# A change to a kernel

A Trainium2 kernel in raw Bass. Each change is traced through the code before it is run; then its result is given, and at the end why.

## The inputs

The reference program's inputs, by name, type and shape:

~~~text
L0_attn_inputs: float32 [4, 1024, 256]
L0_attn_attn_mask: bool [256, 256]
L0_attn_Wq: float32 [256, 256]
L0_attn_bq: float32 [256]
L0_attn_Wk: float32 [256, 256]
L0_attn_bk: float32 [256]
L0_attn_Wv: float32 [256, 256]
L0_attn_bv: float32 [256]
L0_attn_Wo: float32 [256, 256]
L0_attn_bo: float32 [256]
L0_attn_ln1_g: float32 [256]
L0_attn_ln1_b: float32 [256]
L0_attn_W1: float32 [256, 1024]
L0_attn_b1: float32 [1024]
L0_attn_W2: float32 [1024, 256]
L0_attn_b2: float32 [256]
L0_attn_ln2_g: float32 [256]
L0_attn_ln2_b: float32 [256]
L0_ffn_router_w: float32 [8, 256]
L0_ffn_expert_fc: float32 [8, 256, 1024]
L0_ffn_expert_proj: float32 [8, 256, 1024]
~~~

## The kernel

This version passes the check below. Parts that the changes do not touch are left out, as marked.

~~~python
from contextlib import ExitStack
import concourse.bass as bass
from concourse import mybir
ALU = mybir.AluOpType
ACT = mybir.ActivationFunctionType
F32 = mybir.dt.float32
I32 = mybir.dt.int32
AX_X, AX_XY = mybir.AxisListType.X, mybir.AxisListType.XY
P = 128
B, L, D = 4, 1024, 256
TOK = B * L
H, DH = 16, 16
F = 1024
E, HD = 8, 1024
EPS_FLOW, EPS_LN = 1e-6, 1e-5
KT = D // P
T = 512
NC = T // P
G = TOK // T
GPB = L // T
NT = TOK // P
FT = F // P
HPT = P // DH
ROW = D + 4
SLOTS = NT + E - 1
FE = HD // P
UNDER_FFN = 3
NO_TOKEN = 1 << 20
class Event:
    def __init__(self, sem, per):
        self.sem, self.per = sem, per
    def wait(self, eng, g, k):
        value = g * self.per + k
        if not isinstance(value, int) or value > 0:
            eng.wait_ge(self.sem, value)
EVENTS = {
# ... lines 37 to 41 left out
    "hg": NC, "h1": NC, "h1b": NC,
    "h1t": 2, "h1tc": 2, "w1": FT, "gelu": FT, "w2": FT, "r2": NC, "bs2": NC, "ba2": NC, "ve2": NC, "rs2": NC,
    "n2": NC, "lg2": NC, "l2": NC, "r3": NC, "bs3": NC, "ba3": NC, "ve3": NC, "rs3": NC, "xn": NC, "xr": NC,
    "xrt": NC, "xrtc": NC, "lgm": NC, "lg": NC,
}
SCHEDULE = [
    ("a_proj", 0), ("b_turn", 0), ("b_ffn", 0), ("a_dots1", 0), ("b_ffn", 1), ("a_share1", 0), ("b_ffn", 2),
    ("b_ffn", 3), ("a_dots2", 0), ("b_ffn", 4), ("a_comp", 0), ("a_share2", 0), ("b_ffn", 5), ("a_pairs", 0),
    ("b_ffn", 6), ("a_mix", 0), ("b_ffn", 7), ("a_pairs", 1), ("b_ffn", 8), ("b_tail", 0), ("a_mix", 1),
    ("b_tail", 1), ("a_pairs", 2), ("b_route", 0), ("b_tail", 2), ("a_mix", 2), ("b_logit", 0), ("b_route", 1),
    ("b_tail", 3), ("a_pairs", 3), ("b_logit", 1), ("b_route", 2), ("b_tail", 4), ("a_mix", 3), ("b_logit", 2),
    ("b_route", 3), ("b_logit", 3),
]
def all_groups(eng, steps):
    def beside(ga, half, gb):
        for name, i in SCHEDULE:
            if name in steps:
                if name[0] == "a" and ga is not None:
                    steps[name](ga, half, i)
                if name[0] == "b" and gb is not None:
                    steps[name](gb, 1 - half, i)
    beside(0, 0, None)
    beside(1, 1, 0)
    with eng.Fori(1, G // 2) as i:
        beside(i * 2, 0, i * 2 - 1)
        beside(i * 2 + 1, 1, i * 2)
    beside(None, 0, G - 1)
def build(nc, x_d, xT_d, wqkvo_d, bq_d, bk_d, bv_d, bo_d, g1_d, be1_d, w1_d, b1_d, w2_d, b2_d, g2_d, be2_d,
          rw_d, fc_d, pj_d, out_d):
    ctx = ExitStack()
    with ctx:
        def sb(name, shape, dt=F32, stack=ctx):
            return stack.enter_context(nc.sbuf_tensor(name, shape, dt))
        def sem(name):
            return ctx.enter_context(nc.semaphore(name))
        ident = sb("ident", [P, P])
        upto = sb("upto", [P, P])
        before = sb("before", [P, P])
        ones = sb("ones", [P, P])
        xr = sb("xr", [P, NT, ROW])
        logits = sb("logits", [P, NT, E])
        minus_half = sb("minus_half", [P, 1])
        early, early_i = sb("early", [P, E]), sb("early_i", [P, E], I32)
        tile_at, tile_at_i = sb("tile_at", [P, SLOTS]), sb("tile_at_i", [P, SLOTS], I32)
        part1 = ExitStack()
        def s1(name, shape, dt=F32):
            return sb(name, shape, dt, part1)
        w1 = s1("w1s", [P, KT, F])
        w2 = s1("w2s", [P, FT, D])
        rw = s1("rw", [P, KT, E])
# ... lines 92 to 95 left out
        h1b = s1("h1b", [P, 2, NC, D])
        h1T = s1("h1T", [P, KT, T])
        hT = s1("hT", [P, 2, T])
        r2, n2, lg2, l2, r3, xn = (s1(n, [P, 2, D]) for n in ("r2", "n2", "lg2", "l2", "r3", "xn"))
# ... lines 100 to 102 left out
        xrT = s1("xrT", [P, KT, P])
        empty = s1("empty", [P, ROW])
# ... lines 105 to 116 left out
        xT = s1("xT", [P, 2, KT, T])
# ... lines 118 to 140 left out
        def s2(name, shape, dt=F32):
            return sb(name, shape, dt, part2)
        xs = s2("xs", [P, 3, ROW])
# ... lines 144 to 147 left out
        res, y = s2("res", [P, 3, D]), s2("y", [P, 3, D])
        mst, mmv = s2("mst", [P, 3, 6]), s2("mmv", [P, 3, 2])
        mvare, mrstd = s2("mvare", [P, 3, 1]), s2("mrstd", [P, 3, 1])
        best, first = s2("best", [P, NT]), s2("first", [P, NT])
        hit, key, onehot = (s2(n, [P, NT, E]) for n in ("hit", "key", "onehot"))
        total, upto_tile = s2("total", [P, NT, E]), s2("upto_tile", [P, NT, E])
        count_i, filled = s2("count_i", [P, E], I32), s2("filled", [P, E])
        end, begin_at = s2("end", [P, E]), s2("begin_at", [P, E])
        place = s2("place", [P, NT, E])
        place_own, slot_f = s2("place_own", [P, NT, E]), s2("slot_f", [P, NT])
        slot = s2("slot", [P, NT], I32)
        passed, expert_f = s2("passed", [P, SLOTS, E]), s2("expert_f", [P, SLOTS])
        expert = s2("expert", [P, SLOTS], I32)
        fc = s2("fc", [P, 3, KT, HD])
        pj = s2("pj", [P, E, FE, D])
        part2.close()
        bank = [ctx.enter_context(nc.psum_tensor(f"bank{n}", [P, 512], F32)) for n in range(8)]
        pa, ps0, ps1, pm, pc, pb, po0, po1 = bank
        SUMS, CARRY = 0, 128
        BANK4 = [pa, ps0, ps1, pm]
        PAIR4 = [ps0, ps1, pa, pc]
        xs_d = nc.dram_tensor("routed_rows", [SLOTS * P, ROW], F32, kind="Internal").ap()
        ev = {name: Event(sem(name), per) for name, per in EVENTS.items()}
        S = {name: ev[name].sem for name in ev}
        weights_in, tables_in = sem("weights_in"), sem("tables_in")
        xT_in, x_in = [sem("xT_in0"), sem("xT_in1")], [sem("x_in0"), sem("x_in1")]
# ... lines 174 to 176 left out
        cleared = sem("cleared")
        experts_in = [sem(f"expert{e}_in") for e in range(E)]
        fc_in = [sem(f"fc_in{n}") for n in range(3)]
        scattered, gone = sem("scattered"), sem("gone")
        rt = sem("routing_step")
        sums_up = sem("sums_up")
        xs_in = [sem(f"xs_in{n}") for n in range(3)]
        y_out = [sem(f"y_out{n}") for n in range(3)]
        M = {name: Event(sem("m_" + name), per) for name, per in {
# ... lines 186 to 188 left out
        def apart(eng):
            eng.sem_inc(apart_sem, 1)
        def chunk(c):
            return slice(c * P, (c + 1) * P)
        def row(g, c):
            if isinstance(g, int):
                return xr[:, g * NC + c, 0:D]
            return xr[:, bass.ds(g * NC + c, 1), 0:D].rearrange("p a d -> p (a d)")
        def values(c, n):
            return vpad[:, c:c + n].rearrange("p c j (e k) -> p c (j e) k", e=2)[:, :, :, 0:DH]
        def diag(c):
            return vpad[:, c].rearrange("p j (e k) -> p j e k", e=2)[:, :, :, 0:DH]
        @block.sync
        def _(sp):
# ... lines 203 to 205 left out
            def load_xT(g, half):
                if not isinstance(g, int):
                    ev["proj"].wait(sp, g - 2, 6)
                sp.dma_start(xT[:, half], xT_d[:, :, g * T:g * T + T] if isinstance(g, int) else
                             xT_d[:, :, bass.ds(g * T, T)]).then_inc(xT_in[half], 16)
            def load_x(g, half):
                if not isinstance(g, int):
                    ev["r3"].wait(sp, g - 2, NC)
                src = x_d[:, g * NC:g * NC + NC] if isinstance(g, int) else x_d[:, bass.ds(g * NC, NC)]
                sp.dma_start(x[:, half], src).then_inc(x_in[half], 16)
# ... lines 216 to 222 left out
            sp.dma_start(w2[:], w2_d.rearrange("(k p) n -> p k n", p=P)).then_inc(tables_in, 16)
            sp.dma_start(rw[:], rw_d.rearrange("(k p) n -> p k n", p=P)).then_inc(tables_in, 16)
            load_xT(1, 1)
            load_x(1, 1)
            sp.wait_ge(cleared, 1)
            for a in range(3):
                n = SLOTS // 3
                sp.dma_start(xs_d.rearrange("(s p) r -> p s r", p=P)[:, a * n:a * n + n, :],
                             empty[:].unsqueeze(1).broadcast_to([P, n, ROW])).then_inc(gone, 16)
            with sp.Fori(1, G // 2) as i:
                for half in range(2):
                    load_xT(i * 2 + half, half)
                    load_x(i * 2 + half, half)
            def load_expert(e):
                sp.dma_start(pj[:, e], pj_d[e].rearrange("(k p) n -> p k n", p=P)).then_inc(experts_in[e], 16)
            ev["h1"].wait(sp, G - 1, NC)
            for e in range(UNDER_FFN, E):
                load_expert(e)
            for name in ("h1b", "l2", "xr", "lg"):
                ev[name].wait(sp, G - 1, NC)
            for e in range(UNDER_FFN):
                load_expert(e)
# ... lines 245 to 253 left out
            def load_rows(t, s):
                j = t * 3 + s
                if not isinstance(t, int):
                    M["res"].wait(sp, j - 3, 1)
                    apart(sp)
                src = xs_d[j * P:j * P + P, :] if isinstance(j, int) else xs_d[bass.ds(j * P, P), :]
                sp.dma_start(xs[:, s], src).then_inc(xs_in[s], 16)
            sp.wait_ge(rt, R_DONE)
            for s in range(3):
                load_up(0, s)
            sp.wait_ge(scattered, 16 * NT)
            for s in range(3):
                load_rows(0, s)
            with sp.Fori(1, SLOTS // 3) as t:
# ... lines 268 to 273 left out
        def _(pe):
            pe.wait_ge(weights_in, 16 * 4)
            pe.wait_ge(masks_done, 1)
            pe.wait_ge(vector_ready, TABLES)
            wq, wk, wv, wo = (wqkvo[:, n] for n in range(4))
            def project(g, half, _):
                pe.wait_ge(xT_in[half], (g - half) * 8 + 16)
                for n, w in enumerate((wq, wq, wk, wk)):
                    m = n % 2
                    if n == 0:
                        ev["r1"].wait(pe, g - 1, NC)
                    if n == 1:
                        ev["sttmp"].wait(pe, g - 1, NC)
                    if n == 2:
                        ev["sm"].wait(pe, g - 1, 4 * NC)
                    if n == 3:
                        ev["xatc"].wait(pe, g - 1, NC)
                    for k in range(KT):
                        last = nc.tensor.matmul(BANK4[n][:], w[:, k, chunk(m)], xT[:, half, k, :],
                                                start=(k == 0), stop=(k == KT - 1))
                    last.then_inc(S["proj"], 1)
                for n in range(2):
                    ev["sig"].wait(pe, g, n + 1)
                    for c in range(2):
                        for k in range(KT):
                            last = nc.tensor.matmul(BANK4[n][:, c * D:c * D + D], xT[:, half, k, chunk(2 * n + c)],
                                                    wv[:, k, :], start=(k == 0), stop=(k == KT - 1))
                    last.then_inc(S["proj"], 1)
            def dots(g, ready, done):
                ev[ready].wait(pe, g, 2)
                for c in range(NC):
# ... lines 305 to 399 left out
            def ffn(g, half, f):
# ... lines 401 to 409 left out
                if f > 0:
                    ev["gelu"].wait(pe, g, f)
                    if f == 1:
                        ev["r2"].wait(pe, g - 1, NC)
                        ev["lg"].wait(pe, g - 1, NC)
                    for c in range(NC):
                        last = nc.tensor.matmul((po0, po1)[c // 2][:, (c % 2) * D:(c % 2) * D + D],
                                                hT[:, (f - 1) % 2, chunk(c)], w2[:, f - 1, :],
# ... lines 418 to 428 left out
            def logit(g, half, c):
                ev["xrtc"].wait(pe, g, c + 1)
                ev["r2"].wait(pe, g, 2)
                ev["lg"].wait(pe, g, c)
                for m in range(KT):
                    last = nc.tensor.matmul(po0[:, 0:E], xrT[:, m, :],
                                            rw[:, m, :], start=(m == 0), stop=(m == KT - 1))
                last.then_inc(S["lgm"], 1)
            pe.wait_ge(tables_in, 16 * 10)
            all_groups(pe, {"a_proj": project, "a_dots1": dots1, "a_share1": share1, "a_dots2": dots2,
                            "a_comp": comp_carry, "a_share2": share2, "a_pairs": pairs, "a_mix": mix,
                            "b_turn": turn, "b_ffn": ffn, "b_route": route, "b_logit": logit})
            pe.wait_ge(rt, R_ONEHOT)
            flat = onehot[:].rearrange("p t e -> p (t e)")
            nc.tensor.matmul(pa[:, 0:NT * E], before[:], flat, start=True, stop=True)
            nc.tensor.matmul(ps0[:, 0:NT * E], ones[:], flat, start=True, stop=True).then_inc(sums_up, 1)
            h_bank, x_bank, o_bank = (ps0, ps1), pa, pb
            def turn_rows(t, s):
                j = t * 3 + s
                pe.wait_ge(xs_in[s], t * 16 + 16)
                M["xsT"].wait(pe, j - 1, 1)
                for m in range(KT):
                    last = nc.tensor.transpose(x_bank[:, chunk(m)], xs[:, s, chunk(m)], ident[:])
                last.then_inc(M["turned"].sem, 1)
# ... lines 453 to 471 left out
                    last = nc.tensor.matmul(o_bank[:, 0:D], actT[:, s, f, :], pj[:, bass.ds(own, 1), f, :].rearrange("p a n -> p (a n)"),
                                            start=(f == 0), stop=(f == FE - 1))
                last.then_inc(M["down"].sem, 1)
            pe.wait_ge(rt, R_DONE)
            for e in range(E):
                pe.wait_ge(experts_in[e], 16)
            turn_rows(0, 0)
# ... lines 479 to 496 left out
        def _(act):
            act.wait_ge(weights_in, 16 * 4)
            act.wait_ge(tables_in, 16 * 10)
            def squash(g, half, _):
                for n in range(4):
                    ev["proj"].wait(act, g, n + 1)
                    dst, bias, m = (qT, bq, n) if n < 2 else (kT, bk, n - 2)
                    nc.scalar.activation(dst[:, m, :], BANK4[n][:], ACT.Sigmoid, bias=bias[:, m:m + 1])\
                        .then_inc(S["sig"], 1)
# ... lines 506 to 540 left out
                    .then_inc(S["gelu"], 1)
            def take_row(g, half, c):
                ev["xn"].wait(act, g, c + 1)
                nc.scalar.activation(row(g, c), xn[:, c % 2], ACT.Copy).then_inc(S["xr"], 1)
                ev["xrt"].wait(act, g, c + 1)
                ev["lgm"].wait(act, g, c)
                nc.scalar.activation(xrT[:].rearrange("p a b -> p (a b)"), pb[:, 0:D], ACT.Copy)\
                    .then_inc(S["xrtc"], 1)
            all_groups(act, {"a_proj": squash, "a_dots2": exps,
                             "a_share2": split_q, "a_pairs": take_k, "a_mix": take_x, "b_turn": take_h, "b_ffn": gelu,
                             "b_route": take_row})
# ... lines 552 to 569 left out
        def _(pool):
            made = [0]
            def make(ins):
                made[0] += 1
                ins.then_inc(masks, 1)
                pool.wait_ge(masks, made[0])
# ... lines 576 to 613 left out
            make(nc.gpsimd.memset(total_ex[:], 0.0))
            make(nc.gpsimd.iota(early_i[:], [[1, E]], base=-E, channel_multiplier=0))
            make(nc.gpsimd.tensor_copy(early[:], early_i[:]))
            make(nc.gpsimd.iota(tile_at_i[:], [[P, SLOTS]], base=0, channel_multiplier=0))
            make(nc.gpsimd.tensor_copy(tile_at[:], tile_at_i[:]))
            make(nc.gpsimd.memset(vpad[:], 0.0))
            pool.sem_inc(masks_done, 1)
            make(nc.gpsimd.iota(xr[:].bitcast(I32)[:, :, D:ROW], [[P, NT], [0, ROW - D]], base=0,
                                channel_multiplier=1))
            make(nc.gpsimd.memset(empty[:, 0:D], 0.0))
            make(nc.gpsimd.memset(empty[:].bitcast(I32)[:, D:ROW], NO_TOKEN))
            pool.sem_inc(cleared, 1)
            pool.wait_ge(tables_in, 16 * 10)
            def add_bo(g, half, _):
                pool.wait_ge(x_in[half], (g - half) * 8 + 16)
                ev["r1"].wait(pool, g - 1, NC)
                nc.gpsimd.tensor_tensor(xb[:], x[:, half], bo[:].unsqueeze(1).broadcast_to([P, NC, D]), ALU.add)\
                    .then_inc(S["xb"], 1)
# ... lines 632 to 643 left out
                nc.gpsimd.tensor_tensor(h1b[:, half, c], h1[:, half, c], b2[:], ALU.add).then_inc(S["h1b"], 1)
# ... lines 645 to 656 left out
                nc.gpsimd.tensor_tensor(l2[:, c % 2], lg2[:, c % 2], be2[:], ALU.add).then_inc(S["l2"], 1)
# ... lines 658 to 661 left out
                    apart(pool)
                    nc.gpsimd.tensor_scalar(qm[:, 1, m], cc[:, 0, m], parity[:, 1:2], None, ALU.mult)\
                        .then_inc(S["qm1"], 1)
            all_groups(pool, {"a_proj": add_bo, "a_share2": split_q, "a_mix": norm1, "b_tail": norm2})
            pool.wait_ge(rt, R_DONE)
            pool.wait_ge(gone, 16 * 3)
            for t in range(NT):
                nc.gpsimd.indirect_dma_start(
                    out=xs_d, out_offset=bass.IndirectOffsetOnAxis(ap=slot[:, t:t + 1], axis=0),
                    in_=xr[:, t, :], in_offset=None).then_inc(scattered, 16)
            def store(t, s):
                M["vare"].wait(pool, t * 3 + s, 1)
                nc.gpsimd.tensor_tensor(mrstd[:, s], mvare[:, s], minus_half[:], ALU.pow).then_inc(M["rstd"].sem, 1)
                M["y"].wait(pool, t * 3 + s, 1)
# ... lines 676 to 683 left out
        def _(dve):
            dve.wait_ge(masks_done, 1)
            made = [0]
            def make(ins):
                made[0] += 1
                ins.then_inc(vector_ready, 1)
                dve.wait_ge(vector_ready, made[0])
# ... lines 691 to 712 left out
            def dot(w, other, done):
                flat = cc[:, w].rearrange("p m t -> p (m t)")
                nc.vector.scalar_tensor_tensor(flat, other[:].rearrange("p m t -> p (m t)"), EPS_FLOW, flat,
                                               ALU.add, ALU.mult).then_inc(S[done], 1)
            def begin(g, half, _):
                ev["sig"].wait(dve, g, 4)
                ev["upd"].wait(dve, g - 1, NC)
                for w in range(2):
                    for m in range(KT):
                        scan(cc[:, w, m], (kT, qT)[w][:, m], EPS_FLOW if half == 0 else
                             carry1[:, 2 * w + m:2 * w + m + 1], "scan1")
                ev["scan1"].wait(dve, g, 4)
                nc.vector.tensor_copy(carry1[:].unsqueeze(2), cc[:, :, :, T - 1:T].rearrange("p w m t -> p (w m) t"))\
                    .then_inc(S["carry1"], 1)
                ev["carry1"].wait(dve, g, 1)
                dot(0, qT, "dot1")
                dot(1, kT, "dot1")
                for n in range(2):
                    ev["proj"].wait(dve, g, 5 + n)
                    nc.vector.tensor_tensor(values(2 * n, 2), BANK4[n][:].rearrange("p (c h d) -> p c h d", c=2, d=DH),
                                            bv[:].rearrange("p (h d) -> p h d", d=DH).unsqueeze(1).broadcast_to(
                                                [P, 2, H, DH]), ALU.add).then_inc(S["v"], 1)
# ... lines 735 to 821 left out
            def tail(g, half, c):
# ... lines 823 to 830 left out
                if c > 0:
# ... lines 832 to 836 left out
                    ev["xr"].wait(dve, g, d - 1)
                    ev["xrt"].wait(dve, g, d - 1)
                    norm(g, d + 1, 2, r3[:, d % 2], xn[:, d % 2], d, "xn")
            def take_logits(g, half, c):
                ev["lgm"].wait(dve, g, c + 1)
                at = logits[:, g * NC + c, :] if isinstance(g, int) else logits[:, bass.ds(g * NC + c, 1), :]\
                    .rearrange("p a e -> p (a e)")
                nc.vector.tensor_copy(at, po0[:, 0:E])\
                    .then_inc(S["lg"], 1)
            all_groups(dve, {"a_proj": begin, "a_dots1": share1, "a_share1": scaled, "a_dots2": conserve,
                             "a_comp": scale_q, "a_share2": scaled_q, "a_pairs": pairs, "a_mix": mix,
                             "b_tail": tail, "b_logit": take_logits})
            steps = [0]
            def step(ins):
                steps[0] += 1
                ins.then_inc(rt, 1)
                dve.wait_ge(rt, steps[0])
            def over_e(tile):
                return tile[:].unsqueeze(2).broadcast_to([P, NT, E])
            def over_t(tile):
                return tile[:].unsqueeze(1).broadcast_to([P, NT, E])
            ev["lg"].wait(dve, G - 1, NC)
            ev["lgm"].wait(dve, G - 1, NC)
            step(nc.vector.tensor_reduce(best[:], logits[:], AX_X, ALU.max))
            step(nc.vector.tensor_tensor(hit[:], logits[:], over_e(best), ALU.is_equal))
            step(nc.vector.tensor_tensor(key[:], hit[:], over_t(early), ALU.mult))
            step(nc.vector.tensor_reduce(first[:], key[:], AX_X, ALU.min))
            step(nc.vector.tensor_tensor(onehot[:], over_t(early), over_e(first), ALU.is_equal))
            assert steps[0] == R_ONEHOT
            dve.wait_ge(sums_up, 1)
            step(nc.vector.tensor_copy(total[:].rearrange("p t e -> p (t e)"), ps0[:, 0:NT * E]))
            for e in range(E):
                step(nc.vector.tensor_tensor_scan(upto_tile[:, :, e], ones[:, 0:NT], total[:, :, e], 0.0,
                                                  ALU.mult, ALU.add))
            step(nc.vector.tensor_scalar(count_i[:], upto_tile[:, NT - 1, :], float(P - 1), None, ALU.add))
            step(nc.vector.tensor_scalar(count_i[:], count_i[:], 7, 7, ALU.arith_shift_right,
                                         ALU.logical_shift_left))
            step(nc.vector.tensor_copy(filled[:], count_i[:]))
            step(nc.vector.tensor_tensor_scan(end[:], ones[:, 0:E], filled[:], 0.0, ALU.mult, ALU.add))
            step(nc.vector.tensor_tensor(begin_at[:], end[:], filled[:], ALU.subtract))
            step(nc.vector.tensor_tensor(place[:], upto_tile[:], total[:], ALU.subtract))
            step(nc.vector.tensor_tensor(place[:], place[:], over_t(begin_at), ALU.add))
            step(nc.vector.tensor_tensor(place[:], pa[:, 0:NT * E].rearrange("p (t e) -> p t e", e=E), place[:],
                                         ALU.add))
            step(nc.vector.tensor_tensor(place_own[:], place[:], onehot[:], ALU.mult))
            step(nc.vector.tensor_reduce(slot_f[:], place_own[:], AX_X, ALU.add))
            step(nc.vector.tensor_copy(slot[:], slot_f[:]))
            step(nc.vector.tensor_tensor(passed[:], tile_at[:].unsqueeze(2).broadcast_to([P, SLOTS, E]),
                                         end[:].unsqueeze(1).broadcast_to([P, SLOTS, E]), ALU.is_ge))
            step(nc.vector.tensor_reduce(expert_f[:], passed[:], AX_X, ALU.add))
            step(nc.vector.tensor_scalar(expert[:], expert_f[:], float(E - 1), None, ALU.min))
            assert steps[0] == R_DONE
            def square(t, s):
                j = t * 3 + s
                for n, src in enumerate((ps0, ps1)):
                    M["relu"].wait(dve, j, n + 1)
                    M["down"].wait(dve, j - 3, 1)
                    nc.vector.tensor_tensor(actT[:, s, 4 * n:4 * n + 4, :].rearrange("p f t -> p (f t)"), src[:],
                                            relu[:, n], ALU.mult).then_inc(M["act"].sem, 1)
            def finish(t, s):
                j = t * 3 + s
                M["down"].wait(dve, j, 1)
                dve.wait_ge(xs_in[s], t * 16 + 16)
                if not isinstance(t, int) or t > 0:
                    dve.wait_ge(y_out[s], t * 16)
                    apart(dve)
                nc.vector.tensor_copy(token[:, s:s + 1], xs[:, s, D:D + 1].bitcast(I32)).then_inc(M["token"].sem, 1)
                nc.vector.tensor_tensor(res[:, s], pb[:, 0:D], xs[:, s, 0:D], ALU.add).then_inc(M["res"].sem, 1)
                M["res"].wait(dve, j, 1)
                nc.vector.bn_stats(mst[:, s], res[:, s]).then_inc(M["stats"].sem, 1)
                M["stats"].wait(dve, j, 1)
                apart(dve)
                nc.vector.bn_aggr(mmv[:, s], mst[:, s]).then_inc(M["aggr"].sem, 1)
                M["aggr"].wait(dve, j, 1)
                nc.vector.tensor_scalar(mvare[:, s], mmv[:, s, 1:2], EPS_LN, None, ALU.add)\
                    .then_inc(M["vare"].sem, 1)
                M["rstd"].wait(dve, j, 1)
                nc.vector.tensor_scalar(y[:, s], res[:, s], mmv[:, s, 0:1], mrstd[:, s], ALU.subtract, ALU.mult)\
                    .then_inc(M["y"].sem, 1)
# ... lines 916 to 924 left out
                    finish(t, s)
            finish(SLOTS // 3 - 1, 2)
TABLES = 3 + 4 + 1 + 2 * 5
R_ONEHOT = 5
R_DONE = R_ONEHOT + 1 + E + 11 + 3
_INS = ["x", "xT", "wqkvo", "bq", "bk", "bv", "bo", "g1", "be1", "w1", "b1", "w2", "b2", "g2", "be2", "rw", "fc", "pj"]
def kernel(**inputs):
    import numpy as np
# ... lines 933 to 936 left out
    def columns(vector):
        return vector.reshape(-1, P).T
# ... lines 939 to 952 left out
    args = [nc.dram_tensor(n, arrays[n].shape, mybir.dt.from_np(arrays[n].dtype), kind="ExternalInput").ap()
            for n in arrays]
    out = nc.dram_tensor("out_rows", [TOK, D], F32, kind="ExternalOutput").ap()
# ... lines 956 to 959 left out
~~~

## The check

Each version is built for the chip and then run in the instruction-level simulator with its race detector on. The run must end, and the outputs must be finite and agree with the reference within bounds. A version can fail by a data race, a semaphore race, a deadlock, NaN or inf, wrong values, a read of memory that it has not written, or a refusal by the build. The simulator fills memory that was never written with NaN and refuses most reads of bytes that still belong to an earlier tile. The race detector takes semaphore waits and drains, with what follows from them, as order. Queue order serves between TensorE's matmuls and transposes, except in the row-tile case below; on another engine it does not order a compute instruction's write after an earlier compute instruction's read, whatever the distance. It also counts as data races, when nothing orders them, two engines on one PSUM bank and 32-partition quadrant, reads included; two matmuls from different row tiles of one tiling mode into one bank and quadrant; and two Pool instructions in which different Q7 cores both read or both write the same 16 partitions, the cores being counted from each operand's start partition. A wait on an engine's compute instruction covers its earlier compute instructions. Most reads of SBUF or PSUM bytes last written under another tensor's name are refused, padding included.

## Change 1, to the kernel above

~~~diff
--- before.py
+++ after.py
@@ -42,30 +42,32 @@
     "hg": NC, "h1": NC, "h1b": NC,
     "h1t": 2, "h1tc": 2, "w1": FT, "gelu": FT, "w2": FT, "r2": NC, "bs2": NC, "ba2": NC, "ve2": NC, "rs2": NC,
     "n2": NC, "lg2": NC, "l2": NC, "r3": NC, "bs3": NC, "ba3": NC, "ve3": NC, "rs3": NC, "xn": NC, "xr": NC,
-    "xrt": NC, "xrtc": NC, "lgm": NC, "lg": NC,
+    "xrt": NC, "xrtc": NC, "lgm": NC, "choose": 5, "count": 1, "place": 3, "acc": 1, "slot": 1,
 }
 SCHEDULE = [
-    ("a_proj", 0), ("b_turn", 0), ("b_ffn", 0), ("a_dots1", 0), ("b_ffn", 1), ("a_share1", 0), ("b_ffn", 2),
+    ("a_proj", 0), ("c_count", 0), ("a_proj", 1), ("a_proj", 2), ("a_proj", 3), ("a_proj", 4), ("a_proj", 5),
+    ("b_turn", 0), ("b_ffn", 0), ("a_dots1", 0), ("b_ffn", 1), ("a_share1", 0), ("b_ffn", 2),
     ("b_ffn", 3), ("a_dots2", 0), ("b_ffn", 4), ("a_comp", 0), ("a_share2", 0), ("b_ffn", 5), ("a_pairs", 0),
     ("b_ffn", 6), ("a_mix", 0), ("b_ffn", 7), ("a_pairs", 1), ("b_ffn", 8), ("b_tail", 0), ("a_mix", 1),
     ("b_tail", 1), ("a_pairs", 2), ("b_route", 0), ("b_tail", 2), ("a_mix", 2), ("b_logit", 0), ("b_route", 1),
     ("b_tail", 3), ("a_pairs", 3), ("b_logit", 1), ("b_route", 2), ("b_tail", 4), ("a_mix", 3), ("b_logit", 2),
-    ("b_route", 3), ("b_logit", 3),
+    ("b_route", 3), ("b_logit", 3), ("b_choose", 0),
 ]
+LAG = {"a": 0, "b": 1, "c": 2}
 def all_groups(eng, steps):
-    def beside(ga, half, gb):
+    def period(n, half):
         for name, i in SCHEDULE:
             if name in steps:
-                if name[0] == "a" and ga is not None:
-                    steps[name](ga, half, i)
-                if name[0] == "b" and gb is not None:
-                    steps[name](gb, 1 - half, i)
-    beside(0, 0, None)
-    beside(1, 1, 0)
-    with eng.Fori(1, G // 2) as i:
-        beside(i * 2, 0, i * 2 - 1)
-        beside(i * 2 + 1, 1, i * 2)
-    beside(None, 0, G - 1)
+                g = n - LAG[name[0]]
+                if not isinstance(n, int) or 0 <= g < G:
+                    steps[name](g, half ^ (LAG[name[0]] & 1), i)
+    for n in range(4):
+        period(n, n % 2)
+    with eng.Fori(2, G // 2) as i:
+        period(i * 2, 0)
+        period(i * 2 + 1, 1)
+    period(G, 0)
+    period(G + 1, 1)
 def build(nc, x_d, xT_d, wqkvo_d, bq_d, bk_d, bv_d, bo_d, g1_d, be1_d, w1_d, b1_d, w2_d, b2_d, g2_d, be2_d,
           rw_d, fc_d, pj_d, out_d):
     ctx = ExitStack()
@@ -78,8 +80,13 @@
         upto = sb("upto", [P, P])
         before = sb("before", [P, P])
         ones = sb("ones", [P, P])
-        xr = sb("xr", [P, NT, ROW])
-        logits = sb("logits", [P, NT, E])
+        xrow = sb("xrow", [P, 2, NC, ROW])
+        best, first = sb("best", [P, NC]), sb("first", [P, NC])
+        hit, key, onehot = (sb(n, [P, NC, E]) for n in ("hit", "key", "onehot"))
+        place, place_own, slot_f = sb("place", [P, NC, E]), sb("place_own", [P, NC, E]), sb("slot_f", [P, NC])
+        slot = sb("slot", [P, 2, NC], I32)
+        acc, begin_at = sb("acc", [P, E]), sb("begin_at", [P, E])
+        begin_i = sb("begin_i", [P, E], I32)
         minus_half = sb("minus_half", [P, 1])
         early, early_i = sb("early", [P, E]), sb("early_i", [P, E], I32)
         tile_at, tile_at_i = sb("tile_at", [P, SLOTS]), sb("tile_at_i", [P, SLOTS], I32)
@@ -148,25 +155,21 @@
         res, y = s2("res", [P, 3, D]), s2("y", [P, 3, D])
         mst, mmv = s2("mst", [P, 3, 6]), s2("mmv", [P, 3, 2])
         mvare, mrstd = s2("mvare", [P, 3, 1]), s2("mrstd", [P, 3, 1])
-        best, first = s2("best", [P, NT]), s2("first", [P, NT])
-        hit, key, onehot = (s2(n, [P, NT, E]) for n in ("hit", "key", "onehot"))
-        total, upto_tile = s2("total", [P, NT, E]), s2("upto_tile", [P, NT, E])
         count_i, filled = s2("count_i", [P, E], I32), s2("filled", [P, E])
-        end, begin_at = s2("end", [P, E]), s2("begin_at", [P, E])
-        place = s2("place", [P, NT, E])
-        place_own, slot_f = s2("place_own", [P, NT, E]), s2("slot_f", [P, NT])
-        slot = s2("slot", [P, NT], I32)
+        end, unused = s2("end", [P, E]), s2("unused", [P, E])
         passed, expert_f = s2("passed", [P, SLOTS, E]), s2("expert_f", [P, SLOTS])
-        expert = s2("expert", [P, SLOTS], I32)
+        skipped, over = s2("skipped", [P, SLOTS, E]), s2("over", [P, SLOTS])
+        expert, at_tile = s2("expert", [P, SLOTS], I32), s2("at_tile", [P, SLOTS], I32)
         fc = s2("fc", [P, 3, KT, HD])
         pj = s2("pj", [P, E, FE, D])
         part2.close()
         bank = [ctx.enter_context(nc.psum_tensor(f"bank{n}", [P, 512], F32)) for n in range(8)]
         pa, ps0, ps1, pm, pc, pb, po0, po1 = bank
         SUMS, CARRY = 0, 128
+        EARLIER, TOTAL = NC * E, 2 * NC * E
         BANK4 = [pa, ps0, ps1, pm]
         PAIR4 = [ps0, ps1, pa, pc]
-        xs_d = nc.dram_tensor("routed_rows", [SLOTS * P, ROW], F32, kind="Internal").ap()
+        xs_d = nc.dram_tensor("routed_rows", [(E * NT + 1) * P, ROW], F32, kind="Internal").ap()
         ev = {name: Event(sem(name), per) for name, per in EVENTS.items()}
         S = {name: ev[name].sem for name in ev}
         weights_in, tables_in = sem("weights_in"), sem("tables_in")
@@ -177,9 +180,10 @@
         cleared = sem("cleared")
         experts_in = [sem(f"expert{e}_in") for e in range(E)]
         fc_in = [sem(f"fc_in{n}") for n in range(3)]
-        scattered, gone = sem("scattered"), sem("gone")
+        ids_next = sem("ids_next")
+        scattered, gone = [sem("scattered0"), sem("scattered1")], [sem("gone0"), sem("gone1")]
+        spare_in = sem("spare_in")
         rt = sem("routing_step")
-        sums_up = sem("sums_up")
         xs_in = [sem(f"xs_in{n}") for n in range(3)]
         y_out = [sem(f"y_out{n}") for n in range(3)]
         M = {name: Event(sem("m_" + name), per) for name, per in {
@@ -190,10 +194,9 @@
             eng.sem_inc(apart_sem, 1)
         def chunk(c):
             return slice(c * P, (c + 1) * P)
-        def row(g, c):
-            if isinstance(g, int):
-                return xr[:, g * NC + c, 0:D]
-            return xr[:, bass.ds(g * NC + c, 1), 0:D].rearrange("p a d -> p (a d)")
+        def wait_scattered(eng, g, half):
+            if not isinstance(g, int) or g >= 2:
+                eng.wait_ge(scattered[half], (g - half) * (NC * 16 // 2))
         def values(c, n):
             return vpad[:, c:c + n].rearrange("p c j (e k) -> p c (j e) k", e=2)[:, :, :, 0:DH]
         def diag(c):
@@ -224,21 +227,29 @@
             sp.dma_start(rw[:], rw_d.rearrange("(k p) n -> p k n", p=P)).then_inc(tables_in, 16)
             load_xT(1, 1)
             load_x(1, 1)
+            tiles_d = xs_d.rearrange("(s p) r -> p s r", p=P)
+            def empty_tiles(g, half):
+                wait_scattered(sp, g, half)
+                for e in range(E):
+                    at = e * NT + g * NC
+                    dst = tiles_d[:, at:at + NC, :] if isinstance(g, int) else tiles_d[:, bass.ds(at, NC), :]
+                    sp.dma_start(dst, empty[:].unsqueeze(1).broadcast_to([P, NC, ROW])).then_inc(gone[half], 16)
             sp.wait_ge(cleared, 1)
-            for a in range(3):
-                n = SLOTS // 3
-                sp.dma_start(xs_d.rearrange("(s p) r -> p s r", p=P)[:, a * n:a * n + n, :],
-                             empty[:].unsqueeze(1).broadcast_to([P, n, ROW])).then_inc(gone, 16)
+            sp.dma_start(tiles_d[:, E * NT:E * NT + 1, :], empty[:].unsqueeze(1).broadcast_to([P, 1, ROW]))\
+                .then_inc(spare_in, 16)
+            for g in range(2):
+                empty_tiles(g, g)
             with sp.Fori(1, G // 2) as i:
                 for half in range(2):
                     load_xT(i * 2 + half, half)
                     load_x(i * 2 + half, half)
+                    empty_tiles(i * 2 + half, half)
             def load_expert(e):
                 sp.dma_start(pj[:, e], pj_d[e].rearrange("(k p) n -> p k n", p=P)).then_inc(experts_in[e], 16)
             ev["h1"].wait(sp, G - 1, NC)
             for e in range(UNDER_FFN, E):
                 load_expert(e)
-            for name in ("h1b", "l2", "xr", "lg"):
+            for name in ("h1b", "l2", "xr", "lgm"):
                 ev[name].wait(sp, G - 1, NC)
             for e in range(UNDER_FFN):
                 load_expert(e)
@@ -256,12 +267,16 @@
                 if not isinstance(t, int):
                     M["res"].wait(sp, j - 3, 1)
                     apart(sp)
-                src = xs_d[j * P:j * P + P, :] if isinstance(j, int) else xs_d[bass.ds(j * P, P), :]
-                sp.dma_start(xs[:, s], src).then_inc(xs_in[s], 16)
-            sp.wait_ge(rt, R_DONE)
+                at = at_tile[0:1, j:j + 1] if isinstance(j, int) else at_tile[0:1, bass.ds(j, 1)]
+                n = sp.value_load(at, min_val=0, max_val=E * NT)
+                sp.dma_start(xs[:, s], tiles_d[:, bass.ds(n, 1), :].rearrange("p a r -> p (a r)")).then_inc(xs_in[s], 16)
+            sp.wait_ge(rt, R_EXPERT)
             for s in range(3):
                 load_up(0, s)
-            sp.wait_ge(scattered, 16 * NT)
+            sp.wait_ge(rt, R_DONE)
+            sp.wait_ge(spare_in, 16)
+            for half in range(2):
+                sp.wait_ge(scattered[half], 16 * NT // 2)
             for s in range(3):
                 load_rows(0, s)
             with sp.Fori(1, SLOTS // 3) as t:
@@ -276,10 +291,11 @@
             pe.wait_ge(masks_done, 1)
             pe.wait_ge(vector_ready, TABLES)
             wq, wk, wv, wo = (wqkvo[:, n] for n in range(4))
-            def project(g, half, _):
-                pe.wait_ge(xT_in[half], (g - half) * 8 + 16)
-                for n, w in enumerate((wq, wq, wk, wk)):
-                    m = n % 2
+            def project(g, half, n):
+                if n == 0:
+                    pe.wait_ge(xT_in[half], (g - half) * 8 + 16)
+                if n < 4:
+                    w, m = (wq, wq, wk, wk)[n], n % 2
                     if n == 0:
                         ev["r1"].wait(pe, g - 1, NC)
                     if n == 1:
@@ -291,14 +307,14 @@
                     for k in range(KT):
                         last = nc.tensor.matmul(BANK4[n][:], w[:, k, chunk(m)], xT[:, half, k, :],
                                                 start=(k == 0), stop=(k == KT - 1))
-                    last.then_inc(S["proj"], 1)
-                for n in range(2):
-                    ev["sig"].wait(pe, g, n + 1)
+                else:
+                    ev["sig"].wait(pe, g, n - 3)
                     for c in range(2):
                         for k in range(KT):
-                            last = nc.tensor.matmul(BANK4[n][:, c * D:c * D + D], xT[:, half, k, chunk(2 * n + c)],
+                            last = nc.tensor.matmul(BANK4[n - 4][:, c * D:c * D + D],
+                                                    xT[:, half, k, chunk(2 * (n - 4) + c)],
                                                     wv[:, k, :], start=(k == 0), stop=(k == KT - 1))
-                    last.then_inc(S["proj"], 1)
+                last.then_inc(S["proj"], 1)
             def dots(g, ready, done):
                 ev[ready].wait(pe, g, 2)
                 for c in range(NC):
@@ -411,7 +427,7 @@
                     ev["gelu"].wait(pe, g, f)
                     if f == 1:
                         ev["r2"].wait(pe, g - 1, NC)
-                        ev["lg"].wait(pe, g - 1, NC)
+                        ev["acc"].wait(pe, g - 1, 1)
                     for c in range(NC):
                         last = nc.tensor.matmul((po0, po1)[c // 2][:, (c % 2) * D:(c % 2) * D + D],
                                                 hT[:, (f - 1) % 2, chunk(c)], w2[:, f - 1, :],
@@ -429,19 +445,26 @@
             def logit(g, half, c):
                 ev["xrtc"].wait(pe, g, c + 1)
                 ev["r2"].wait(pe, g, 2)
-                ev["lg"].wait(pe, g, c)
-                for m in range(KT):
-                    last = nc.tensor.matmul(po0[:, 0:E], xrT[:, m, :],
-                                            rw[:, m, :], start=(m == 0), stop=(m == KT - 1))
+                for m in range(KT):
+                    last = nc.tensor.matmul(po0[:, c * E:c * E + E], xrT[:, m, :],
+                                            rw[:, m, :], start=(m == 0), stop=(m == KT - 1), skip_group_check=True)
                 last.then_inc(S["lgm"], 1)
+            def count(g, half, _):
+                ev["choose"].wait(pe, g, 5)
+                own = onehot[:].rearrange("p c e -> p (c e)")
+                nc.tensor.matmul(po0[:, EARLIER:EARLIER + NC * E], before[:], own, start=True, stop=False,
+                                 skip_group_check=True)
+                for d in range(1, NC):
+                    nc.tensor.matmul(po0[:, EARLIER + d * E:EARLIER + NC * E], ones[:], own[:, 0:(NC - d) * E],
+                                     start=False, stop=(d == NC - 1), skip_group_check=True)
+                for c in range(NC):
+                    last = nc.tensor.matmul(po0[:, TOTAL:TOTAL + E], ones[:], own[:, c * E:c * E + E],
+                                            start=(c == 0), stop=(c == NC - 1), skip_group_check=True)
+                last.then_inc(S["count"], 1)
             pe.wait_ge(tables_in, 16 * 10)
             all_groups(pe, {"a_proj": project, "a_dots1": dots1, "a_share1": share1, "a_dots2": dots2,
                             "a_comp": comp_carry, "a_share2": share2, "a_pairs": pairs, "a_mix": mix,
-                            "b_turn": turn, "b_ffn": ffn, "b_route": route, "b_logit": logit})
-            pe.wait_ge(rt, R_ONEHOT)
-            flat = onehot[:].rearrange("p t e -> p (t e)")
-            nc.tensor.matmul(pa[:, 0:NT * E], before[:], flat, start=True, stop=True)
-            nc.tensor.matmul(ps0[:, 0:NT * E], ones[:], flat, start=True, stop=True).then_inc(sums_up, 1)
+                            "b_turn": turn, "b_ffn": ffn, "b_route": route, "b_logit": logit, "c_count": count})
             h_bank, x_bank, o_bank = (ps0, ps1), pa, pb
             def turn_rows(t, s):
                 j = t * 3 + s
@@ -472,7 +495,7 @@
                     last = nc.tensor.matmul(o_bank[:, 0:D], actT[:, s, f, :], pj[:, bass.ds(own, 1), f, :].rearrange("p a n -> p (a n)"),
                                             start=(f == 0), stop=(f == FE - 1))
                 last.then_inc(M["down"].sem, 1)
-            pe.wait_ge(rt, R_DONE)
+            pe.wait_ge(rt, R_EXPERT)
             for e in range(E):
                 pe.wait_ge(experts_in[e], 16)
             turn_rows(0, 0)
@@ -497,8 +520,8 @@
         def _(act):
             act.wait_ge(weights_in, 16 * 4)
             act.wait_ge(tables_in, 16 * 10)
-            def squash(g, half, _):
-                for n in range(4):
+            def squash(g, half, n):
+                if n < 4:
                     ev["proj"].wait(act, g, n + 1)
                     dst, bias, m = (qT, bq, n) if n < 2 else (kT, bk, n - 2)
                     nc.scalar.activation(dst[:, m, :], BANK4[n][:], ACT.Sigmoid, bias=bias[:, m:m + 1])\
@@ -541,7 +564,9 @@
                     .then_inc(S["gelu"], 1)
             def take_row(g, half, c):
                 ev["xn"].wait(act, g, c + 1)
-                nc.scalar.activation(row(g, c), xn[:, c % 2], ACT.Copy).then_inc(S["xr"], 1)
+                if c == 0:
+                    wait_scattered(act, g, half)
+                nc.scalar.activation(xrow[:, half, c, 0:D], xn[:, c % 2], ACT.Copy).then_inc(S["xr"], 1)
                 ev["xrt"].wait(act, g, c + 1)
                 ev["lgm"].wait(act, g, c)
                 nc.scalar.activation(xrT[:].rearrange("p a b -> p (a b)"), pb[:, 0:D], ACT.Copy)\
@@ -614,17 +639,23 @@
             make(nc.gpsimd.memset(total_ex[:], 0.0))
             make(nc.gpsimd.iota(early_i[:], [[1, E]], base=-E, channel_multiplier=0))
             make(nc.gpsimd.tensor_copy(early[:], early_i[:]))
-            make(nc.gpsimd.iota(tile_at_i[:], [[P, SLOTS]], base=0, channel_multiplier=0))
+            make(nc.gpsimd.iota(begin_i[:], [[NT * P, E]], base=0, channel_multiplier=0))
+            make(nc.gpsimd.tensor_copy(begin_at[:], begin_i[:]))
+            make(nc.gpsimd.tensor_copy(acc[:], begin_i[:]))
+            make(nc.gpsimd.iota(tile_at_i[:], [[1, SLOTS]], base=0, channel_multiplier=0))
             make(nc.gpsimd.tensor_copy(tile_at[:], tile_at_i[:]))
             make(nc.gpsimd.memset(vpad[:], 0.0))
             pool.sem_inc(masks_done, 1)
-            make(nc.gpsimd.iota(xr[:].bitcast(I32)[:, :, D:ROW], [[P, NT], [0, ROW - D]], base=0,
-                                channel_multiplier=1))
+            make(nc.gpsimd.memset(xrow[:], 0.0))
+            ids = xrow[:].rearrange("p a c r -> p (a c) r").bitcast(I32)[:, :, D:D + 1]
+            make(nc.gpsimd.iota(ids, [[P, 2 * NC], [0, 1]], base=-L, channel_multiplier=1))
             make(nc.gpsimd.memset(empty[:, 0:D], 0.0))
             make(nc.gpsimd.memset(empty[:].bitcast(I32)[:, D:ROW], NO_TOKEN))
             pool.sem_inc(cleared, 1)
             pool.wait_ge(tables_in, 16 * 10)
-            def add_bo(g, half, _):
+            def add_bo(g, half, n):
+                if n > 0:
+                    return
                 pool.wait_ge(x_in[half], (g - half) * 8 + 16)
                 ev["r1"].wait(pool, g - 1, NC)
                 nc.gpsimd.tensor_tensor(xb[:], x[:, half], bo[:].unsqueeze(1).broadcast_to([P, NC, D]), ALU.add)\
@@ -662,13 +693,22 @@
                     apart(pool)
                     nc.gpsimd.tensor_scalar(qm[:, 1, m], cc[:, 0, m], parity[:, 1:2], None, ALU.mult)\
                         .then_inc(S["qm1"], 1)
-            all_groups(pool, {"a_proj": add_bo, "a_share2": split_q, "a_mix": norm1, "b_tail": norm2})
-            pool.wait_ge(rt, R_DONE)
-            pool.wait_ge(gone, 16 * 3)
-            for t in range(NT):
-                nc.gpsimd.indirect_dma_start(
-                    out=xs_d, out_offset=bass.IndirectOffsetOnAxis(ap=slot[:, t:t + 1], axis=0),
-                    in_=xr[:, t, :], in_offset=None).then_inc(scattered, 16)
+            def scatter(g, half, _):
+                wait_scattered(pool, g, half)
+                apart(pool)
+                mine = xrow[:, half].bitcast(I32)[:, :, D:D + 1]
+                nc.gpsimd.tensor_scalar(mine, mine, L, None, ALU.add).then_inc(ids_next, 1)
+                pool.wait_ge(ids_next, g + 1)
+                ev["xr"].wait(pool, g, NC)
+                pool.wait_ge(gone[half], (g - half) * (E * 16 // 2) + E * 16)
+                ev["slot"].wait(pool, g, 1)
+                apart(pool)
+                for c in range(NC):
+                    nc.gpsimd.indirect_dma_start(
+                        out=xs_d, out_offset=bass.IndirectOffsetOnAxis(ap=slot[:, half, c:c + 1], axis=0),
+                        in_=xrow[:, half, c, :], in_offset=None).then_inc(scattered[half], 16)
+            all_groups(pool, {"a_proj": add_bo, "a_share2": split_q, "a_mix": norm1, "b_tail": norm2,
+                              "c_count": scatter})
             def store(t, s):
                 M["vare"].wait(pool, t * 3 + s, 1)
                 nc.gpsimd.tensor_tensor(mrstd[:, s], mvare[:, s], minus_half[:], ALU.pow).then_inc(M["rstd"].sem, 1)
@@ -714,7 +754,9 @@
                 flat = cc[:, w].rearrange("p m t -> p (m t)")
                 nc.vector.scalar_tensor_tensor(flat, other[:].rearrange("p m t -> p (m t)"), EPS_FLOW, flat,
                                                ALU.add, ALU.mult).then_inc(S[done], 1)
-            def begin(g, half, _):
+            def begin(g, half, n):
+                if n < 5:
+                    return
                 ev["sig"].wait(dve, g, 4)
                 ev["upd"].wait(dve, g - 1, NC)
                 for w in range(2):
@@ -837,54 +879,60 @@
                     ev["xr"].wait(dve, g, d - 1)
                     ev["xrt"].wait(dve, g, d - 1)
                     norm(g, d + 1, 2, r3[:, d % 2], xn[:, d % 2], d, "xn")
-            def take_logits(g, half, c):
-                ev["lgm"].wait(dve, g, c + 1)
-                at = logits[:, g * NC + c, :] if isinstance(g, int) else logits[:, bass.ds(g * NC + c, 1), :]\
-                    .rearrange("p a e -> p (a e)")
-                nc.vector.tensor_copy(at, po0[:, 0:E])\
-                    .then_inc(S["lg"], 1)
+            def over_e(tile, n):
+                return tile[:].unsqueeze(2).broadcast_to([P, n, E])
+            def over_t(tile, n):
+                return tile[:].unsqueeze(1).broadcast_to([P, n, E])
+            def choose(g, half, _):
+                lg = po0[:, 0:NC * E].rearrange("p (c e) -> p c e", e=E)
+                ev["lgm"].wait(dve, g, NC)
+                nc.vector.tensor_reduce(best[:], lg, AX_X, ALU.max).then_inc(S["choose"], 1)
+                ev["choose"].wait(dve, g, 1)
+                nc.vector.tensor_tensor(hit[:], lg, over_e(best, NC), ALU.is_equal).then_inc(S["choose"], 1)
+                ev["choose"].wait(dve, g, 2)
+                nc.vector.tensor_tensor(key[:], hit[:], over_t(early, NC), ALU.mult).then_inc(S["choose"], 1)
+                ev["choose"].wait(dve, g, 3)
+                nc.vector.tensor_reduce(first[:], key[:], AX_X, ALU.min).then_inc(S["choose"], 1)
+                ev["choose"].wait(dve, g, 4)
+                nc.vector.tensor_tensor(onehot[:], over_t(early, NC), over_e(first, NC), ALU.is_equal)\
+                    .then_inc(S["choose"], 1)
+            def place_rows(g, half, _):
+                ev["count"].wait(dve, g, 1)
+                ev["acc"].wait(dve, g - 1, 1)
+                nc.vector.tensor_tensor(place[:], po0[:, EARLIER:EARLIER + NC * E].rearrange("p (c e) -> p c e", e=E),
+                                        over_t(acc, NC), ALU.add).then_inc(S["place"], 1)
+                ev["place"].wait(dve, g, 1)
+                nc.vector.tensor_tensor(place_own[:], place[:], onehot[:], ALU.mult).then_inc(S["place"], 1)
+                nc.vector.tensor_tensor(acc[:], po0[:, TOTAL:TOTAL + E], acc[:], ALU.add).then_inc(S["acc"], 1)
+                ev["place"].wait(dve, g, 2)
+                nc.vector.tensor_reduce(slot_f[:], place_own[:], AX_X, ALU.add).then_inc(S["place"], 1)
+                ev["place"].wait(dve, g, 3)
+                wait_scattered(dve, g, half)
+                nc.vector.tensor_copy(slot[:, half], slot_f[:]).then_inc(S["slot"], 1)
             all_groups(dve, {"a_proj": begin, "a_dots1": share1, "a_share1": scaled, "a_dots2": conserve,
                              "a_comp": scale_q, "a_share2": scaled_q, "a_pairs": pairs, "a_mix": mix,
-                             "b_tail": tail, "b_logit": take_logits})
+                             "b_tail": tail, "b_choose": choose, "c_count": place_rows})
             steps = [0]
             def step(ins):
                 steps[0] += 1
                 ins.then_inc(rt, 1)
                 dve.wait_ge(rt, steps[0])
-            def over_e(tile):
-                return tile[:].unsqueeze(2).broadcast_to([P, NT, E])
-            def over_t(tile):
-                return tile[:].unsqueeze(1).broadcast_to([P, NT, E])
-            ev["lg"].wait(dve, G - 1, NC)
-            ev["lgm"].wait(dve, G - 1, NC)
-            step(nc.vector.tensor_reduce(best[:], logits[:], AX_X, ALU.max))
-            step(nc.vector.tensor_tensor(hit[:], logits[:], over_e(best), ALU.is_equal))
-            step(nc.vector.tensor_tensor(key[:], hit[:], over_t(early), ALU.mult))
-            step(nc.vector.tensor_reduce(first[:], key[:], AX_X, ALU.min))
-            step(nc.vector.tensor_tensor(onehot[:], over_t(early), over_e(first), ALU.is_equal))
-            assert steps[0] == R_ONEHOT
-            dve.wait_ge(sums_up, 1)
-            step(nc.vector.tensor_copy(total[:].rearrange("p t e -> p (t e)"), ps0[:, 0:NT * E]))
-            for e in range(E):
-                step(nc.vector.tensor_tensor_scan(upto_tile[:, :, e], ones[:, 0:NT], total[:, :, e], 0.0,
-                                                  ALU.mult, ALU.add))
-            step(nc.vector.tensor_scalar(count_i[:], upto_tile[:, NT - 1, :], float(P - 1), None, ALU.add))
-            step(nc.vector.tensor_scalar(count_i[:], count_i[:], 7, 7, ALU.arith_shift_right,
-                                         ALU.logical_shift_left))
+            ev["acc"].wait(dve, G - 1, 1)
+            step(nc.vector.tensor_tensor(filled[:], acc[:], begin_at[:], ALU.subtract))
+            step(nc.vector.tensor_scalar(count_i[:], filled[:], float(P - 1), None, ALU.add))
+            step(nc.vector.tensor_scalar(count_i[:], count_i[:], 7, None, ALU.arith_shift_right))
             step(nc.vector.tensor_copy(filled[:], count_i[:]))
             step(nc.vector.tensor_tensor_scan(end[:], ones[:, 0:E], filled[:], 0.0, ALU.mult, ALU.add))
-            step(nc.vector.tensor_tensor(begin_at[:], end[:], filled[:], ALU.subtract))
-            step(nc.vector.tensor_tensor(place[:], upto_tile[:], total[:], ALU.subtract))
-            step(nc.vector.tensor_tensor(place[:], place[:], over_t(begin_at), ALU.add))
-            step(nc.vector.tensor_tensor(place[:], pa[:, 0:NT * E].rearrange("p (t e) -> p t e", e=E), place[:],
-                                         ALU.add))
-            step(nc.vector.tensor_tensor(place_own[:], place[:], onehot[:], ALU.mult))
-            step(nc.vector.tensor_reduce(slot_f[:], place_own[:], AX_X, ALU.add))
-            step(nc.vector.tensor_copy(slot[:], slot_f[:]))
             step(nc.vector.tensor_tensor(passed[:], tile_at[:].unsqueeze(2).broadcast_to([P, SLOTS, E]),
-                                         end[:].unsqueeze(1).broadcast_to([P, SLOTS, E]), ALU.is_ge))
+                                         over_t(end, SLOTS), ALU.is_ge))
             step(nc.vector.tensor_reduce(expert_f[:], passed[:], AX_X, ALU.add))
             step(nc.vector.tensor_scalar(expert[:], expert_f[:], float(E - 1), None, ALU.min))
+            assert steps[0] == R_EXPERT
+            step(nc.vector.tensor_scalar(unused[:], filled[:], -1.0, float(NT), ALU.mult, ALU.add))
+            step(nc.vector.tensor_tensor(skipped[:], passed[:], over_t(unused, SLOTS), ALU.mult))
+            step(nc.vector.tensor_reduce(over[:], skipped[:], AX_X, ALU.add))
+            step(nc.vector.tensor_tensor(over[:], over[:], tile_at[:], ALU.add))
+            step(nc.vector.tensor_scalar(at_tile[:], over[:], float(E * NT), None, ALU.min))
             assert steps[0] == R_DONE
             def square(t, s):
                 j = t * 3 + s
@@ -925,8 +973,8 @@
                     finish(t, s)
             finish(SLOTS // 3 - 1, 2)
 TABLES = 3 + 4 + 1 + 2 * 5
-R_ONEHOT = 5
-R_DONE = R_ONEHOT + 1 + E + 11 + 3
+R_EXPERT = 8
+R_DONE = R_EXPERT + 5
 _INS = ["x", "xT", "wqkvo", "bq", "bk", "bv", "bo", "g1", "be1", "w1", "b1", "w2", "b2", "g2", "be2", "rw", "fc", "pj"]
 def kernel(**inputs):
     import numpy as np
~~~

### Trace

1. Hunks in order.
- EVENTS drops `lg` and adds `choose` 5, `count` 1, `place` 3, `acc` 1 and `slot` 1.
- SCHEDULE splits `a_proj` in six and adds `c_count` and `b_choose`. `all_groups` becomes `period` with a lag of 0, 1 or 2.
- `xr` and `logits` go. `xrow`, the routing tiles, `acc` and `begin_at` are now allocated for the whole kernel.
- The second SBUF part loses small tiles before `fc` and `pj`, and gains `unused`, `skipped`, `over` and `at_tile`.
- `routed_rows` has 257 tiles. `scattered` and `gone` are per half, and `spare_in` and `ids_next` are new.
- SP clears tiles per group and loads rows through `value_load`. PE counts in `po0`, Pool scatters per group, and DVE chooses and places per group.

2. Periods. G = 8. The static periods 0..3 give c groups 0 and 1. The loop i = 2, 3 covers periods 4..7 with c groups 2..5. Period 8 gives b 7 and c 6; period 9 gives c 7. For b at period 8 the half is 0 ^ 1 = 1, right for group 7. For c at period 9 the half stays 1. All groups run once.

3. Counts. `wait_scattered` for g = 2 is 2 * 32 = 64, the four scatters of group 0. For g = 7 it is (7 - 1) * 32 = 192, groups 1, 3 and 5. `gone` for g = 0 is 128, for g = 2 is 256, and for g = 7 is 6 * 64 + 128 = 512. Each batch is issued only after the previous batch of its half was waited for, so early completions cannot fill a count. SP's last value is 256 per half.

4. Can SP deadlock, since `empty_tiles(2, 0)` precedes `load_xT(3, 1)`? It needs `scatter(0)` at period 2, which needs group 2's loads (already issued), `gone[0]` >= 128 and `slot`. `place_rows(0)` needs `count`, and PE reaches it after `project(2, 0, 0)`. No input of group 3 is needed. Likewise `empty_tiles(7, 1)` needs `scatter(5)` at period 7, and group 7's loads precede it. No cycle.

5. PSUM. Each logit group finishes its KT matmuls before the next start. The `EARLIER` start sets bits over 32 columns, and d = 1..3 accumulate in subranges of them. The `TOTAL` start clears bits but not data, as the Trainium skill's PSUM page states. `choose` waits for all four logits, `count` waits for `choose` 5, and `ffn` at f = 1 waits for `acc` of g - 1, whose DVE instruction follows the `place` read. Each DVE instruction has at most one PSUM tensor.

6. DVE tiles. `best` through `onehot` have a wait between each pair. Can `onehot` of g overwrite what count g - 1 reads? `place_rows` waited for `count`, and `place` 2 covers the `place_own` read. `acc` is rewritten after `place` 1. `slot[:, half]` waits for the scatters of g - 2. These close.

7. Rows and ids. `xrow` is memset and its id column filled before Pool's later work; `xn` depends on `l2`, a later Pool instruction, so ACT's write is ordered. Ids start at -1024; group 0 adds 1024 and gives 0..511, group 1 gives 512..1023, and group 2 gives 1024 on. ACT writes columns 0:D and Pool writes column D. The next id update waits for the earlier scatter.

8. Placement. Expert e starts at e * 4096 rows. Group g can reach at most tile 4g + 3 of its expert, already cleared. At the end `filled` counts tiles, and `at_tile` is j plus the unused tiles of the passed experts. For an unused j this is at least 256, and the minimum gives spare tile 256. `value_load` bounds match 257 tiles. R_EXPERT = 8 and R_DONE = 13 equal the printed steps.

9. Lifetime of `empty`. It lies in part 1 and was read by three early DMAs. Now `empty_tiles(7, 1)` reads it after the last `load_x`. Next on SP come `load_expert(3..7)` behind `h1`, then `load_expert(0..2)` behind `h1b`, `l2`, `xr` and `lgm`, then `load_up` behind R_EXPERT. Does any of these imply `gone[1]` >= 512? Its only printed waiter is `scatter(7)` in period 9. `lgm` comes from PE, and `acc` of group 7 needs only `count`. No chain contains the clearing DMA.

10. Do the bytes overlap? Printed tiles before `empty` sum to 8192 + 8192 + 64 + 8192 + 4096 + 4096 + 12288 + 1024 = 46144 bytes, plus lines left out. If both parts start at one base, part 2 before `fc` holds 3120 + 6144 + 120 + about 3250, plus lines 144 to 147 (`actT` from its use at least 12288, with `xsT`, `relu` and `token`), roughly 32 KB in all. Then `fc` takes 24576 and `pj` 65536, so the two run from about 32 to 122 KB. `empty` falls in `fc` or `pj`. The exact offset is partly left out, but the range is wide.

11. Does queue order close it? The Trainium skill's DMA page says that nothing orders DMAs across the 16 engines and that the completion semaphore is the order to rely on. In the old code many SP loads came after the clears and were waited for through `xT_in` and `x_in`, which can carry them. Here no later SP load is waited for before the overwrites. `load_rows` is safe because it waits for `scattered[1]`, and that contains `gone[1]`; `fc` and `pj` are not. Lines 245 to 253, with `load_up`, are left out; `experts_in` is waited for by PE only.

12. Weighing. Counting, PSUM groups, ids and slot mapping close, and no deadlock or wrong value was found. The open place is the last clearing DMA reading `empty` while expert or up weights are loaded over it with no wait on `gone`. In real time the clear ends long before, so values would be right, but a detector counting only waits would report it. The layout is partly unseen and the detector's view of one DMA queue is uncertain. The forecast is a data race, with moderate confidence.

Verdict before the run: it fails with a data race (chance of passing: 47 in 100).

### Result

The version passed the check.

## Why change 1 passed

A near version failed with a semaphore race:

~~~text
SemaphoreRace: Activation (I-4101) waits for semaphore $177 scattered >= 64, which can be met by Pool (I-4790) (incremented it to 16), Pool (I-4793) (incremented it to 32), Pool (I-4796) (incremented it to 48), Pool (I-4799) (incremented it to 64) and also by Pool (I-4896) (incremented it to 80), Pool (I-4899) (incremented it to 96), Pool (I-4902) (incremented it to 112), Pool (I-4905) (incremented it to 128): on hardware the wait may pass after either.
~~~

From that version to this one (the hunks that bear on the fault; one other is left out):

~~~diff
--- before.py
+++ after.py
@@ -43,5 +43,5 @@
     "h1t": 2, "h1tc": 2, "w1": FT, "gelu": FT, "w2": FT, "r2": NC, "bs2": NC, "ba2": NC, "ve2": NC, "rs2": NC,
     "n2": NC, "lg2": NC, "l2": NC, "r3": NC, "bs3": NC, "ba3": NC, "ve3": NC, "rs3": NC, "xn": NC, "xr": NC,
-    "xrt": NC, "xrtc": NC, "lgm": NC, "choose": 5, "count": 1, "place": 3, "acc": 1, "slot": 1, "scattered": 16 * NC,
+    "xrt": NC, "xrtc": NC, "lgm": NC, "choose": 5, "count": 1, "place": 3, "acc": 1, "slot": 1,
 }
 SCHEDULE = [
@@ -182,5 +182,6 @@
         fc_in = [sem(f"fc_in{n}") for n in range(3)]
         ids_next = sem("ids_next")
-        gone = sem("gone")
+        scattered, gone = [sem("scattered0"), sem("scattered1")], [sem("gone0"), sem("gone1")]
+        spare_in = sem("spare_in")
         rt = sem("routing_step")
         xs_in = [sem(f"xs_in{n}") for n in range(3)]
@@ -194,7 +195,7 @@
         def chunk(c):
             return slice(c * P, (c + 1) * P)
-        def wait_scattered(eng, g):
+        def wait_scattered(eng, g, half):
             if not isinstance(g, int) or g >= 2:
-                eng.wait_ge(S["scattered"], (g - 1) * NC * 16)
+                eng.wait_ge(scattered[half], (g - half) * (NC * 16 // 2))
         def values(c, n):
             return vpad[:, c:c + n].rearrange("p c j (e k) -> p c (j e) k", e=2)[:, :, :, 0:DH]
@@ -228,19 +229,20 @@
             load_x(1, 1)
             tiles_d = xs_d.rearrange("(s p) r -> p s r", p=P)
-            def empty_tiles(g):
+            def empty_tiles(g, half):
+                wait_scattered(sp, g, half)
                 for e in range(E):
                     at = e * NT + g * NC
                     dst = tiles_d[:, at:at + NC, :] if isinstance(g, int) else tiles_d[:, bass.ds(at, NC), :]
-                    sp.dma_start(dst, empty[:].unsqueeze(1).broadcast_to([P, NC, ROW])).then_inc(gone, 16)
+                    sp.dma_start(dst, empty[:].unsqueeze(1).broadcast_to([P, NC, ROW])).then_inc(gone[half], 16)
             sp.wait_ge(cleared, 1)
             sp.dma_start(tiles_d[:, E * NT:E * NT + 1, :], empty[:].unsqueeze(1).broadcast_to([P, 1, ROW]))\
-                .then_inc(gone, 16)
+                .then_inc(spare_in, 16)
             for g in range(2):
-                empty_tiles(g)
+                empty_tiles(g, g)
             with sp.Fori(1, G // 2) as i:
                 for half in range(2):
                     load_xT(i * 2 + half, half)
                     load_x(i * 2 + half, half)
-                    empty_tiles(i * 2 + half)
+                    empty_tiles(i * 2 + half, half)
             def load_expert(e):
                 sp.dma_start(pj[:, e], pj_d[e].rearrange("(k p) n -> p k n", p=P)).then_inc(experts_in[e], 16)
@@ -562,5 +566,5 @@
                 ev["xn"].wait(act, g, c + 1)
                 if c == 0:
-                    wait_scattered(act, g)
+                    wait_scattered(act, g, half)
                 nc.scalar.activation(xrow[:, half, c, 0:D], xn[:, c % 2], ACT.Copy).then_inc(S["xr"], 1)
                 ev["xrt"].wait(act, g, c + 1)
@@ -691,5 +695,5 @@
                         .then_inc(S["qm1"], 1)
             def scatter(g, half, _):
-                wait_scattered(pool, g)
+                wait_scattered(pool, g, half)
                 apart(pool)
                 mine = xrow[:, half].bitcast(I32)[:, :, D:D + 1]
@@ -697,5 +701,5 @@
                 pool.wait_ge(ids_next, g + 1)
                 ev["xr"].wait(pool, g, NC)
-                pool.wait_ge(gone, (g + 1) * E * 16 + 16)
+                pool.wait_ge(gone[half], (g - half) * (E * 16 // 2) + E * 16)
                 ev["slot"].wait(pool, g, 1)
                 apart(pool)
@@ -703,5 +707,5 @@
                     nc.gpsimd.indirect_dma_start(
                         out=xs_d, out_offset=bass.IndirectOffsetOnAxis(ap=slot[:, half, c:c + 1], axis=0),
-                        in_=xrow[:, half, c, :], in_offset=None).then_inc(S["scattered"], 16)
+                        in_=xrow[:, half, c, :], in_offset=None).then_inc(scattered[half], 16)
             all_groups(pool, {"a_proj": add_bo, "a_share2": split_q, "a_mix": norm1, "b_tail": norm2,
                               "c_count": scatter})
@@ -904,5 +908,5 @@
                 nc.vector.tensor_reduce(slot_f[:], place_own[:], AX_X, ALU.add).then_inc(S["place"], 1)
                 ev["place"].wait(dve, g, 3)
-                wait_scattered(dve, g)
+                wait_scattered(dve, g, half)
                 nc.vector.tensor_copy(slot[:, half], slot_f[:]).then_inc(S["slot"], 1)
             all_groups(dve, {"a_proj": begin, "a_dots1": share1, "a_share1": scaled, "a_dots2": conserve,
~~~

The scatters are where the near version broke: up to two groups' indirect DMAs are in flight, and a DMA's +16 arrives in pieces. In the near version all groups raised one `scattered`. Pool's `wait_scattered` skips g below 2, so group 1's four scatters (I-4896 to I-4905) could run beside group 0's (I-4790 to I-4799). Activation's `scattered >= 64`, the wait `(g - 1) * NC * 16` for g = 2, could then be met by either.

`.then_inc(scattered[half], 16)` separates them. On `scattered[0]` the next increments are group 2's. Pool first waits for 64, then for `xr`, `gone[half]` and `slot` of group 2. Activation, SP and DVE each pass their own wait for 64 before raising those. So every waiter is ordered before the next batch. For g = 7 the same holds with 192.

The rule comes from the message. The Trainium skill's DMA page supports it on the chip: two DMAs in flight that share a semaphore can meet a wait early, so each slot in flight needs its own.

The trace in hindsight. Step 9 holds for the printed lines: no printed wait before those loads covers `gone[1] >= 512`. Steps 11 and 12 went wrong ("`fc` and `pj` are not" safe): they turned that missing wait into a race. The overlap of `empty` with `pj` or `fc` was never established, and the detector's view of a write behind a read on one DMA queue, which step 12 itself called uncertain, was never settled.

Step 11 cited that nothing orders DMAs across the 16 engines and that the completion semaphore is the order to rely on. The same page says that within one queue of one engine, a later descriptor's completion guarantees that the earlier one has finished reading. The clears and `load_expert` are both SP DMAs with 128 partitions outermost in their SBUF patterns, so they likely meet on the same queues. Whether the queue or an unprinted wait satisfied the detector is not shown, and the pass does not settle this for the chip.

Step 3 reached the right separation, and its ground is enough: Pool issues the next batch of a half only after its own wait for the previous one, so the new increments are ordered after those that the other waits counted. Activation, SP and DVE also pass their waits first, through `xr`, `gone[half]` and `slot`.

To carry over. When DMAs of several groups move into a pipelined loop, check for each wait that every uncounted batch on the same semaphore is ordered after the wait or after the increments that the wait counted. Before calling a buffer reuse between DMAs a race, establish that the bytes overlap and what the shared queue guarantees about the earlier read.
